# A change to a kernel

A Trainium2 kernel in Tile. Each change is traced through the code before it is run; then its result is given, and at the end why.

## The kernel

This version passes the check below. Parts that the changes do not touch are left out, as marked.

~~~python
import math
from contextlib import ExitStack
import concourse.bass as bass
import concourse.tile as tile
from concourse import bass_isa, mybir
from concourse._compat import with_exitstack
from concourse.masks import make_identity
F32 = mybir.dt.float32
BF16 = mybir.dt.bfloat16
I32 = mybir.dt.int32
AF = mybir.ActivationFunctionType
ALU = mybir.AluOpType
AX = mybir.AxisListType
PSUM = bass.MemoryType.PSUM
P = 128
HALF = 512
# ... lines 17 to 23 left out
class Buf:
    def __init__(self, pool, name):
        self.pool, self.name = pool, name
        self.place = None
        self.used = 0.0
        self.left = 0
        self.parts = {}
    @property
    def t(self):
        return self.place.tile
class Place:
    def __init__(self, tile):
        self.tile = tile
        self.holder = None
        self.free = 0.0
class Step:
    def __init__(self, engine, us, due, emit, lag):
        self.engine, self.us, self.due, self.emit, self.lag = engine, us, due, emit, lag
        self.waits = 0
        self.next = []
        self.bufs = []
        self.ready = 0.0
# ... lines 46 to 52 stand in the diff
        self.turns = {}
    def pool(self, name, tiles, in_turn=False):
        self.places[name] = [Place(t) for t in tiles]
        if in_turn:
            self.turns[name] = []
    def step(self, engine, us, due, emit, reads=(), writes=(), lag=None, holds=(), floor=0.0):
        s = Step(engine, us, due, emit, self.LAG if lag is None else lag)
        s.ready = floor
        for buf in holds:
            s.bufs.append(buf)
            buf.left += 1
        follows = set()
        for keys, writing in ((reads, False), (writes, True)):
            for key in keys:
                buf, part = key if isinstance(key, tuple) else (key, None)
                if buf not in s.bufs:
                    s.bufs.append(buf)
                    buf.left += 1
                buf.parts.setdefault(part, [None, []])
                for p, (writer, readers) in buf.parts.items():
                    if part is None or p is None or p == part:
                        if writer:
                            follows.add(writer)
                        if writing:
                            follows.update(readers)
        for keys, writing in ((reads, False), (writes, True)):
            for key in keys:
                buf, part = key if isinstance(key, tuple) else (key, None)
                if writing:
                    for p in list(buf.parts):
                        if part is None or p == part:
                            buf.parts[p] = [s, []]
                else:
                    buf.parts[part][1].append(s)
        follows.discard(s)
        s.waits = len(follows)
        for f in follows:
            f.next.append(s)
        self.steps.append(s)
    def start(self, s, now):
        t = max(s.ready, now)
        wanted = {}
        for buf in s.bufs:
            if buf.place is None:
                wanted[buf.pool] = wanted.get(buf.pool, 0) + 1
        for pool, count in wanted.items():
            if pool in self.turns and any(b.place is None and b not in s.bufs for b in self.turns[pool][:count]):
                return None
            free = sorted(p.free for p in self.places[pool] if p.holder is None)
# ... lines 102 to 105 left out
    def run(self):
        now = {}
        for pool, turns in self.turns.items():
# ... lines 109 to 113 left out
            turns.extend(sorted(first, key=first.get))
# ... lines 115 to 121 left out
        left = len(self.steps)
        while left:
# ... lines 124 to 126 left out
            limit = dues[-1].due + self.AHEAD
            for engine, steps in open_steps.items():
                starts = [(self.start(s, now[engine]), s) for s in steps if s.due <= limit]
                starts = [(t, s) for t, s in starts if t is not None]
                if starts:
                    first = min(t for t, _ in starts) + 0.05
                    t, s = min(((t, s) for t, s in starts if t <= first), key=lambda x: x[1].due)
                    if best is None or t < best[0]:
# ... lines 135 to 137 left out
            for buf in s.bufs:
                if buf.place is None:
                    buf.place = min((p for p in self.places[buf.pool] if p.holder is None), key=lambda p: p.free)
                    buf.place.holder = buf
                    if buf.pool in self.turns:
                        self.turns[buf.pool].remove(buf)
# ... lines 144 to 179 left out
):
    nc = tc.nc
    B, N, F = x.shape
    NB = N // P
    HB = NB // 2
    H1, _, D1 = w1.shape
    H3, _, D3 = w3.shape
    assert F == P and N == 2 * HALF and NB == 8
    assert (H1, D1, H3, D3) == (8, 16, 4, 32) and w0.shape[1] == P and w2.shape[1:] == (P, P)
    G1 = 4
    S3 = 1.0 / math.sqrt(D3)
    SLOT = 2 * P
    W1 = D1 + 1
    W3 = D3 + 1
    F8 = mybir.dt.float8e5
    PAD1 = 32 - W1
    PAD3 = 64 - W3
    const = ctx.enter_context(tc.tile_pool(name="bconst", bufs=1))
# ... lines 198 to 202 left out
    ident = const.tile([P, P], F32, name="b_ident")
    make_identity(nc, ident)
    far = const.tile([P, P], BF16, name="far")
    nc.vector.tensor_scalar(far, ident, -FAR, None, ALU.mult)
    neg_half = const.tile([P, NB], F32, name="b_neg_half")
    nc.gpsimd.memset(neg_half, -0.5)
    neg_one = const.tile([P, 1], F32, name="neg_one")
    nc.gpsimd.memset(neg_one, -1.0)
    w0c = const.tile([P, P + 3], F32, name="w0c")
    w1c = const.tile([P, P + 2 * H1], F32, name="w1c")
    w2c = const.tile([P, 2 * P], F32, name="w2c")
    w3c = const.tile([P, P], F32, name="w3c")
    nc.sync.dma_start(out=w0c[:, :P], in_=w0)
    nc.sync.dma_start(out=w1c[:, :P].rearrange("p (h o) -> p h o", h=H1), in_=w1.rearrange("h f o -> f h o"))
    nc.sync.dma_start(out=w2c[:, P:], in_=w2[1])
    nc.sync.dma_start(out=w3c.rearrange("p (h d) -> p h d", h=H3), in_=w3.rearrange("h f d -> f h d"))
    rows = {}
    for name, row in (("gamma", gamma), ("beta", beta)):
        rows[name] = const.tile([P, P], F32, name=f"b_{name}_bc")
        nc.sync.dma_start(out=rows[name], in_=row.partition_broadcast(P))
    bias = const.tile([3, P], BF16, name="bias")
    ones = const.tile([3, P], BF16, name="ones")
    nc.vector.memset(ones, 1.0)
    with tc.tile_pool(name="bprep", bufs=1) as prep:
        left = prep.tile([1, P], F32, name="b_left")
        nc.sync.dma_start(out=left, in_=self_b.rearrange("(o f) -> o f", o=1))
        for n in range(3):
# ... lines 230 to 232 left out
            nc.sync.dma_start(out=bias[n : n + 1, :], in_=part)
# ... lines 234 to 237 left out
        nc.vector.tensor_copy(w2c[:, :P], pt[:, :P])
# ... lines 239 to 241 left out
            in_=a0.rearrange("k o -> (k o)").partition_broadcast(P),
        )
        t0 = prep.tile([P, 2, P], F32, name="b_t0")
        nc.vector.tensor_tensor(t0, a0_bc, w0c[:, :P].unsqueeze(1).to_broadcast([P, 2, P]), ALU.mult)
        nc.vector.tensor_reduce(w0c[:, P : P + 2], t0, AX.X, ALU.add)
        nc.vector.memset(w0c[:, P + 2 :], -1.0 / F)
        a1_bc = prep.tile([P, H1, 2, D1], F32, name="b_a1_bc")
        nc.sync.dma_start(
            out=a1_bc.rearrange("p h k d -> p (h k d)"),
            in_=a1.rearrange("h k o -> (h k o)").partition_broadcast(P),
        )
        t1 = prep.tile([P, 2, H1, D1], F32, name="b_t1")
        for k in range(2):
            nc.vector.tensor_tensor(
# ... lines 256 to 262 stand in the diff
    def places(pool, count, shape, dtype=F32):
        tiles = [sbuf.tile(shape, dtype, name=f"{pool}_{n}") for n in range(count)]
        plan.pool(pool, tiles)
        return tiles
    def little(pool, shape):
        if pool not in plan.places:
            places(pool, 2, shape)
        return Buf(pool, pool)
    plan.pool("wk", wks)
    plan.pool("acc1", acc1s, in_turn=True)
    plan.pool("first", [None])
# ... lines 274 to 280 stand in the diff
    places("x0", 1, [P, NB, P])
    places("x1", 2, [P, NB, P])
    places("x2", 2, [P, NB, P])
    places("x3", 2, [P, NB, P])
    places("xTc", 2, [P, HALF])
# ... lines 286 to 298 stand in the diff
        nc.vector.memset(t[:, :, P : P + 2], 1.0)
# ... lines 300 to 305 stand in the diff
    def products(xT, w, due, into, us, row=None):
        out = Buf("wk", "products")
        cols = w.shape[1]
# ... lines 309 to 317 stand in the diff
                    lhsT=xT.t[:, k * P : (k + 1) * P],
                    rhs=w,
                    start=row is None,
                    stop=row is None or k % 2 == 1,
                    skip_group_check=row is not None,
                )
        step("PE", us, due, emit, [xT], [out], holds=[into])
        return out, lambda: out.t.rearrange("p (k c) -> p k c", c=SLOT)[:, :, :cols]
    def turned(x_nat, chunk, due):
        pt, xT = Buf("wk", "pt"), Buf("xTc", "xTc")
        step(
            "PE", 0.5, due, lambda: transposes(pt.t, [x_nat.t[:, chunk * HB + k, :] for k in range(HB)]),
            [(x_nat, chunk), xT], [pt],
        )
        step("ACT", 0.47, due, lambda: nc.scalar.copy(xT.t, pt.t[:, :HALF]), [pt], [xT])
# ... lines 333 to 337 left out
    def sums(y, half, tot, due):
        ks = slice(half * HB, (half + 1) * HB)
        step(
            "DVE", 0.62, due, lambda: nc.vector.tensor_reduce(tot.t[:, ks], y.t[:, ks, :], AX.X, ALU.add),
            [(y, half)], [(tot, half)],
        )
    def layernorm(y, tot, due, rest=None):
        off, squared, rstd, shift = (little(n, [P, NB]) for n in ("off", "squared", "rstd", "shift"))
        junk = little("junk", [P, P])
        def minus_mean():
            if rest:
                nc.vector.scalar_tensor_tensor(
                    off.t, in0=tot.t, scalar=-1.0 / F, in1=rest.t, op0=ALU.mult, op1=ALU.add
                )
            else:
                nc.vector.tensor_scalar(off.t, tot.t, -1.0 / F, None, ALU.mult)
        step("DVE", 0.1, due, minus_mean, [tot, rest] if rest else [tot], [off])
        def square(pair):
            for k in (2 * pair, 2 * pair + 1):
                nc.scalar.activation(
                    junk.t, y.t[:, k, :], AF.Square, bias=off.t[:, k : k + 1], accum_out=squared.t[:, k : k + 1]
# ... lines 359 to 365 stand in the diff
            "DVE", 0.1, due,
            lambda: nc.vector.tensor_scalar(rstd.t, squared.t, 1.0 / F, EPS, ALU.mult, ALU.add), [squared], [rstd],
        )
        step(
            "POOL", 2.3, due, lambda: nc.gpsimd.tensor_tensor(rstd.t, rstd.t, neg_half, ALU.pow), [], [rstd], lag=0.3
        )
        due += 3
        step(
            "DVE", 0.1, due, lambda: nc.vector.tensor_tensor(shift.t, off.t, rstd.t, ALU.mult), [off, rstd], [shift]
        )
        def apply(pair):
            for k in (2 * pair, 2 * pair + 1):
                nc.scalar.activation(
                    y.t[:, k, :], y.t[:, k, :], AF.Identity, bias=shift.t[:, k : k + 1], scale=rstd.t[:, k : k + 1]
                )
        for pair in range(4):
            step("ACT", 0.77, due + pair, lambda pair=pair: apply(pair), [shift, rstd], [(y, pair // 2)])
    def rows_everywhere(r, flat, count, due):
        pt, rT = Buf("wk", "pt"), Buf("rT", "rT")
        kept = Buf(f"rows{int(count > 1)}", "rows")
        step(
            "PE", 0.2, due, lambda: nc.tensor.transpose(pt.t[: count * NB, :P], flat(r.t), ident), [r, rT], [pt]
        )
        step("ACT", 0.2, due, lambda: nc.scalar.copy(rT.t[: count * NB, :], pt.t[: count * NB, :P]), [pt], [rT])
# ... lines 390 to 397 left out
    graphs = [{} for _ in range(B)]
    def before0(b, due):
        G = graphs[b]
        G["m"] = [Buf("m", f"m_{b}_{j}") for j in range(NB)]
        for j, m in enumerate(G["m"]):
# ... lines 403 to 407 left out
        x0 = G["x"] = Buf("x0", f"x0_{b}")
        hd = G["hd"] = Buf("hd", f"hd_{b}")
        mean = G["mean"] = little("mean", [P, NB, 1])
        for chunk in range(2):
            xT = Buf("xT0", "xT0")
# ... lines 413 to 419 left out
            ps, view = products(xT, w0c, due, hd, 0.93)
            step(
                "ACT", 0.5, due,
                lambda view=view, chunk=chunk: nc.scalar.copy(
                    hd.t[:, chunk * HB : (chunk + 1) * HB, : P + 2], view()[:, :, : P + 2]
# ... lines 425 to 427 left out
            step(
                "ACT", 0.12, due,
                lambda view=view, chunk=chunk: nc.scalar.copy(
                    mean.t[:, chunk * HB : (chunk + 1) * HB, :], view()[:, :, P + 2 :]
# ... lines 432 to 436 left out
        step("DVE", 0.1, due, lambda: nc.vector.tensor_reduce(top.t, hd.t[:, :, P + 1], AX.X, ALU.max), [hd], [top])
        most = over_partitions(top, bass_isa.ReduceOp.max, [P, 1], due)
        rel, r, q = little("rel0", [P, NB]), little("r0", [P, NB]), little("q0", [P, NB])
        G["q0"] = q
        due += 4
        step(
            "DVE", 0.15, due,
            lambda: nc.vector.tensor_scalar(r.t, hd.t[:, :, P], most.t, 0.0, ALU.add, ALU.max), [hd, most], [r],
        )
        step(
            "DVE", 0.15, due,
# ... lines 448 to 451 left out
        R0 = G["R0"] = Buf("R", f"R0_{b}")
# ... lines 453 to 460 left out
        def scaled(pair):
            for k in (2 * pair, 2 * pair + 1):
                nc.scalar.activation(hd.t[:, k, :P], hd.t[:, k, :P], AF.Copy, scale=hd.t[:, k, P : P + 1])
        for pair in range(4):
            step("ACT", 0.6, due + pair, lambda pair=pair: scaled(pair), [], [(hd, pair)])
        step("SP", 2.0, due, lambda: nc.sync.dma_start(out=x0.t, in_=natural(x[b])), [], [x0], lag=2.5)
    def layer0(b, due):
        G = graphs[b]
        hd, R0, q, m = G["hd"], G["R0"], G["q0"], G["m"]
        y = G["x1"] = Buf("x1", f"x1_{b}")
        tot = little("tot", [P, NB])
        for half in range(2):
            cols = slice(half * HALF, (half + 1) * HALF)
            av = [Buf("acc1", f"av0_{n}") for n in range(2)]
# ... lines 475 to 483 left out
            def weighted(j, z, av=av):
                for k in range(HB):
                    at = (j % 2) * HALF + k * P
                    nc.tensor.matmul(
# ... lines 488 to 492 left out
                        skip_group_check=True,
# ... lines 494 to 500 left out
            for n in range(2):
                rd = little("rd0", [P, 2, 1])
                def share(n=n, rd=rd, half=half, av=av):
                    for k in range(2):
                        nc.scalar.activation(
# ... lines 506 to 509 left out
                            accum_out=tot.t[:, half * HB + 2 * n + k : half * HB + 2 * n + k + 1],
# ... lines 511 to 527 left out
    def before1(b, due):
        G = graphs[b]
        x1 = G["x1"]
        hh = G["hh1"] = Buf("hh1", f"hh1_{b}")
        e = little("e1", [P, NB, 2 * H1])
        def heads():
            return hh.t[:, :, : H1 * W1].rearrange("p k (h c) -> p k h c", c=W1)
        for chunk in range(2):
            ks = slice(chunk * HB, (chunk + 1) * HB)
            xT = turned(x1, chunk, due + chunk)
            ps, view = products(xT, w1c, due + chunk, hh, 1.0)
# ... lines 539 to 591 left out
        step(
            "DVE", 1.14, due,
            lambda: nc.vector.tensor_tensor(
                heads()[:, :, :, :D1],
                heads()[:, :, :, :D1],
                heads()[:, :, :, D1:].to_broadcast([P, NB, H1, D1]),
                ALU.mult,
            ),
            [], [hh],
        )
    def layer1(b, due, span):
        G = graphs[b]
        hh, q, m = G["hh1"], G["q1"], G["m"]
        x2 = G["x2"] = Buf("x2", f"x2_{b}")
        for g in range(2):
            av = [Buf("acc1", f"av1_{half}") for half in range(2)]
            first = Buf("first", "first")
            def weights(j, c, z, g=g):
                h = g * G1 + c
                nc.vector.scalar_tensor_tensor(
                    z.t, in0=G["R"][h].t, scalar=q.t[:, j, h : h + 1], in1=m[j].t, op0=ALU.max, op1=ALU.mult
                )
            def weighted(j, half, zs, g=g, av=av):
                for c in reversed(range(G1)):
                    at = W1 * (g * G1 + c)
                    nc.tensor.matmul(
                        av[half].t[32 * c : 32 * c + 32, :],
                        lhsT=hh.t[:, j, at : at + 32],
                        rhs=zs[c].t[:, half * HALF : (half + 1) * HALF],
# ... lines 621 to 623 left out
            for j in range(NB):
                at = due + span * (g * NB + j) / (2 * NB)
                zs = [Buf("z", f"z1_{j}_{c}") for c in range(G1)]
                for c, z in enumerate(zs):
                    step(
                        "DVE", 1.195, at + span * c / (2 * NB * G1),
                        lambda j=j, c=c, z=z, f=weights: f(j, c, z), [G["R"][g * G1 + c], q, m[j]], [z],
                        holds=av if j else [first],
                    )
                for half in range(2):
                    step(
                        "PE", 0.95, at + span / (2 * NB),
                        lambda j=j, half=half, zs=zs, f=weighted: f(j, half, zs), [*zs, hh], [av[half]],
                        holds=[] if j else [first],
                    )
            at = due + span * (g + 1) / 2
            oT, pt, rd = Buf("oT1", "oT1"), Buf("wk", "pb1"), little("rd1", [P, NB, G1, 1])
            for half in range(2):
                step(
                    "ACT", 0.47, at,
                    lambda half=half, oT=oT, av=av: nc.scalar.copy(
                        oT.t[:, half * HALF : (half + 1) * HALF], av[half].t
                    ),
                    [av[half]], [(oT, half)],
                )
            step(
                "PE", 0.93, at,
# ... lines 651 to 654 left out
            step(
                "DVE", 0.36, at,
                lambda pn=pn, rd=rd: nc.vector.reciprocal(rd.t, pn()[:, :, :, D1 : D1 + 1]), [pt], [rd],
            )
            step(
                "DVE", 0.6, at,
                lambda pn=pn, rd=rd, g=g: nc.vector.tensor_tensor(
                    x2.t.rearrange("p k (h d) -> p k h d", h=H1)[:, :, g * G1 : (g + 1) * G1, :],
                    pn()[:, :, :, :D1],
                    rd.t.to_broadcast([P, NB, G1, D1]),
                    ALU.mult,
                ),
                [pt, rd], [x2],
            )
    def last1(b, due):
        G = graphs[b]
        o, x1, e = G["x2"], G["x1"], Buf("oT1", "e")
        step(
            "ACT", 1.0, due, lambda: nc.scalar.activation(e.t, o.t.rearrange("p k f -> p (k f)"), AF.Exp), [o], [e]
        )
        step(
            "DVE", 1.14, due,
            lambda: nc.vector.scalar_tensor_tensor(o.t, in0=o.t, scalar=0.0, in1=x1.t, op0=ALU.max, op1=ALU.add),
            [x1], [o],
        )
        step(
            "DVE", 1.14, due,
            lambda: nc.vector.scalar_tensor_tensor(o.t, in0=blocks(e.t), scalar=1.0, in1=o.t, op0=ALU.min, op1=ALU.add),
            [e], [o],
        )
        tot = little("tot", [P, NB])
        for half in range(2):
            sums(o, half, tot, due)
        layernorm(o, tot, due + 3)
    def layer2(b, due):
        G = graphs[b]
        x2, m = G["x2"], G["m"]
        total = G["x3"] = Buf("x3", f"x3_{b}")
        y2 = Buf("y2", "y2")
        first, second, third = slice(0, P), slice(P + 2, 2 * P + 2), slice(2 * P + 2, 3 * P + 2)
# ... lines 695 to 701 stand in the diff
                "ACT", 0.47, at, lambda ks=ks, view=view: nc.scalar.copy(y2.t[:, ks, first], view()[:, :, P:]),
                [ps], [(y2, chunk)],
            )
            step(
                "DVE", 0.6, at,
                lambda ks=ks, view=view, rest=rest: nc.vector.tensor_tensor(
                    rest.t, view()[:, :, P:], y2.t[:, ks, first], ALU.subtract
                ),
                [ps, (y2, chunk)], [rest],
            )
            step(
                "ACT", 0.48, at, lambda ks=ks, view=view: nc.scalar.copy(total.t[:, ks, :], view()[:, :, :P]),
                [ps], [(total, chunk)],
            )
            step(
                "ACT", 0.52, at, lambda ks=ks, rest=rest: nc.scalar.copy(y2.t[:, ks, second], rest.t),
                [rest], [(y2, chunk)],
            )
            step(
                "DVE", 0.6, at,
                lambda ks=ks, rest=rest: nc.vector.tensor_tensor(
                    y2.t[:, ks, third], rest.t, y2.t[:, ks, second], ALU.subtract
                ),
                [rest], [(y2, chunk)],
            )
        due += 8
        tot = little("tot", [P, NB])
        for half in range(2):
            ps = Buf("wk", "av2")
            def summed(k, half=half, ps=ps):
                rows_i = slice((half * HB + k) * P, (half * HB + k + 1) * P)
                for j in range(NB):
                    for n, part in enumerate((slice(0, P + 1), second, third)):
                        nc.tensor.matmul(
                            ps.t[:, k * SLOT : k * SLOT + part.stop - part.start],
                            lhsT=m[j].t[:, rows_i],
                            rhs=y2.t[:, j, part],
                            start=j == 0 and n == 0,
                            stop=j == NB - 1 and n == 2,
                            skip_group_check=True,
                        )
            for k in range(HB):
                step("PE", 1.35, due + 8 * half + 2 * k, lambda k=k, f=summed: f(k), [*m, y2], [ps])
            at = due + 8 * half + 8
            deg = degrees[:, b * NB + half * HB : b * NB + (half + 1) * HB, :]
            rd = little("rd2", [P, HB, 1])
            def means(half=half, ps=ps, deg=deg, rd=rd, tot=tot):
                each = ps.t.rearrange("p (k c) -> p k c", c=SLOT)
                nc.vector.tensor_scalar(deg, each[:, :, P : P + 1], 1e-6, None, ALU.max)
                nc.vector.reciprocal(rd.t, deg)
                for k in range(HB):
                    at = half * HB + k
                    nc.vector.scalar_tensor_tensor(
                        total.t[:, at, :],
                        in0=each[:, k, :P],
                        scalar=rd.t[:, k, :],
                        in1=total.t[:, at, :],
                        op0=ALU.mult,
# ... lines 760 to 787 stand in the diff
            [], [total],
        )
        step(
            "DVE", 1.14, due,
            lambda: nc.vector.scalar_tensor_tensor(
                total.t, in0=total.t, scalar=0.0, in1=x2.t, op0=ALU.max, op1=ALU.add
            ),
            [x2], [total],
        )
        tot = little("tot", [P, NB])
        for half in range(2):
            sums(total, half, tot, due + 3)
        layernorm(total, tot, due + 4)
# ... lines 801 to 847 stand in the diff
        step("DVE", 1.35, due, largest, [sq], [norms, bound])
        most = over_partitions(bound, bass_isa.ReduceOp.max, [P, 1], due)
        def lowered():
            nc.vector.tensor_scalar(low.t, most.t, -S3, EXP_ROOM, ALU.mult, ALU.add)
            nc.vector.tensor_scalar(low.t, low.t, 0.0, None, ALU.min)
# ... lines 853 to 897 stand in the diff
                    )
            for j in range(NB):
# ... lines 900 to 907 stand in the diff
                            zs[g].t.rearrange("p h n -> p (h n)"), sc[g].t, AF.Exp, bias=low.t, scale=S3
# ... lines 909 to 918 stand in the diff
            for g in range(2):
                step(
                    "ACT", 0.48, at,
                    lambda g=g, oT=oT, av=av: nc.scalar.copy(oT.t[:, g * HALF : (g + 1) * HALF], av[g].t),
                    [av[g]], [(oT, g)],
                )
            step(
                "PE", 0.93, at,
                lambda oT=oT, pt=pt: transposes(pt.t, [oT.t[:, k * P : (k + 1) * P] for k in range(NB)]),
                [oT], [pt],
            )
            def share(pt=pt, rd=rd, o=o):
                pn = blocks(pt.t).rearrange("p m (c w) -> p m c w", c=2)
                nc.vector.reciprocal(rd.t, pn[:, :, :, D3 : D3 + 1])
                for g in range(2):
                    of_g = slice(g * HB, (g + 1) * HB)
                    nc.vector.tensor_tensor(
                        o.t.rearrange("p k (h d) -> p k h d", h=H3)[:, :, 2 * g : 2 * g + 2, :],
                        pn[:, of_g, :, :D3],
                        rd.t[:, of_g].to_broadcast([P, HB, 2, D3]),
                        ALU.mult,
                    )
            step("DVE", 1.07, at, share, [pt], [rd, o])
            ks = slice(half * HB, (half + 1) * HB)
            step(
                "DVE", 0.6, at,
                lambda ks=ks, o=o: nc.vector.tensor_tensor(x3.t[:, ks, :], x3.t[:, ks, :], o.t, ALU.add),
                [o], [(x3, half)],
            )
# ... lines 948 to 964 stand in the diff
    nc.vector.tensor_reduce(both[:, 0:1], squares, AX.X, ALU.add)
    nc.vector.tensor_reduce(both[:, 1:2], degrees.rearrange("p n c -> p (n c)"), AX.X, ALU.add)
    more = const.tile([P, 1], F32, name="b_more")
    nc.vector.tensor_tensor(more, both[:, 0:1], both[:, 1:2], ALU.add)
    nc.vector.tensor_scalar(more, more, -float(B * NB * N), None, ALU.add)
    nc.gpsimd.partition_all_reduce(more, more, P, bass_isa.ReduceOp.add)
    nc.vector.tensor_scalar(wrong, more, 0.5, 0.0, ALU.is_le, ALU.is_equal)
@with_exitstack
def tile_general(
    ctx: ExitStack,
    tc: tile.TileContext,
    x: bass.AP,
    adjT: bass.AP,
# ... lines 978 to 988 left out
):
    nc = tc.nc
    B, N, F = x.shape
    NB = N // P
    HB = NB // 2
    H1, _, D1 = w1.shape
    H3, _, D3 = w3.shape
    R = w2.shape[0]
    assert F == P and N == 2 * HALF and NB == 8
    assert (H1, D1, H3, D3) == (8, 16, 4, 32) and w0.shape[1] == P and w2.shape[1:] == (P, P)
    G1 = 4
    S3 = 1.0 / math.sqrt(D3)
    const = ctx.enter_context(tc.tile_pool(name="const", bufs=1))
    dram = ctx.enter_context(tc.tile_pool(name="dram", bufs=1, space=bass.MemoryType.DRAM))
    wk_pool = ctx.enter_context(tc.tile_pool(name="wk", bufs=2, space=PSUM))
    acc1_pool = ctx.enter_context(tc.tile_pool(name="acc1", bufs=2, space=PSUM))
    acc_pool = ctx.enter_context(tc.tile_pool(name="acc", bufs=2, space=PSUM))
# ... lines 1006 to 1009 left out
    ident = const.tile([P, P], F32, name="ident")
    make_identity(nc, ident)
    neg_half = const.tile([P, NB], F32, name="neg_half")
    nc.gpsimd.memset(neg_half, -0.5)
    w0_sb = const.tile([P, P], F32, name="w0_sb")
    nc.sync.dma_start(out=w0_sb, in_=w0)
    w1_sb = const.tile([P, H1, D1], F32, name="w1_sb")
    nc.sync.dma_start(out=w1_sb, in_=w1.rearrange("h f o -> f h o"))
    w2_sb = const.tile([P, R - 1, P], F32, name="w2_sb")
    nc.sync.dma_start(out=w2_sb, in_=w2[1:R].rearrange("r f d -> f r d"))
    w3_sb = const.tile([P, H3, D3], F32, name="w3_sb")
    nc.sync.dma_start(out=w3_sb, in_=w3.rearrange("h f d -> f h d"))
    rows = {}
    for name, row in (("b", self_b), ("gamma", gamma), ("beta", beta)):
        rows[name] = const.tile([P, P], F32, name=f"{name}_bc")
        nc.sync.dma_start(out=rows[name], in_=row.partition_broadcast(P))
    self_wT = const.tile([P, P], F32, name="self_wT")
    wa0 = const.tile([P, 2], F32, name="wa0")
    wa1 = const.tile([P, 2 * H1], F32, name="wa1")
    with tc.tile_pool(name="prep", bufs=1) as prep:
# ... lines 1030 to 1040 left out
        nc.vector.tensor_tensor(t0, a0_bc, w0_sb.unsqueeze(1).to_broadcast([P, 2, P]), ALU.mult)
# ... lines 1042 to 1048 left out
        for k in range(2):
            nc.vector.tensor_tensor(t1[:, k], a1_bc[:, :, k, :], w1_sb, ALU.mult)
        nc.vector.tensor_reduce(wa1, t1.rearrange("p k h d -> p (k h) d"), AX.X, ALU.add)
    wa0_bc = const.tile([P, P], F32, name="wa0_bc")
    nc.vector.tensor_copy(wa0_bc, wa0[:, 0:1].to_broadcast([P, P]))
    wa1_bc = const.tile([P, H1, P], F32, name="wa1_bc")
    nc.vector.tensor_copy(wa1_bc, wa1[:, :H1].unsqueeze(2).to_broadcast([P, H1, P]))
    largest = const.tile([P, B * NB], F32, name="largest")
    cmax = const.tile([P, 1], F32, name="cmax")
# ... lines 1058 to 1063 left out
        xT = pool.tile([P, N], F32, **({"tag": "xT"} | where), name=f"xT_{name}")
# ... lines 1065 to 1067 left out
        ps = psum2(f"ps_{tag}")
# ... lines 1069 to 1074 left out
        ps = psum2(f"ps_{tag}")
# ... lines 1076 to 1086 left out
    def spread(lhsT, xT, tag):
        ps = psum2(f"ps_{tag}")
        for h in range(2):
            cols = slice(h * HALF, (h + 1) * HALF)
# ... lines 1091 to 1112 left out
    with (
        tc.tile_pool(name="adj0", bufs=2 * NB) as adj_pool,
        tc.tile_pool(name="p0", bufs=2) as p_pool,
        tc.tile_pool(name="sb0", bufs=2) as sb,
        tc.tile_pool(name="sm0", bufs=2) as small,
    ):
        def layer0(b):
# ... lines 1120 to 1156 left out
            for k0 in range(0, NB, 2):
# ... lines 1158 to 1168 left out
                rd = small.tile([P, 2, 1], F32, tag="rd0", name=f"rd0_{b}_{k0}")
# ... lines 1170 to 1184 left out
    sb = ctx.enter_context(tc.tile_pool(name="sb", bufs=2))
    nat1 = ctx.enter_context(tc.tile_pool(name="nat1", bufs=3))
    nat = ctx.enter_context(tc.tile_pool(name="nat", bufs=4))
    zp = ctx.enter_context(tc.tile_pool(name="z", bufs=5))
    small = ctx.enter_context(tc.tile_pool(name="sm", bufs=2))
    def lowered(bound, tag):
        low = small.tile([P, 1], F32, tag=f"low{tag[0]}", name=f"low_{tag}")
# ... lines 1192 to 1196 left out
        for g, ps in enumerate(av):
# ... lines 1198 to 1203 left out
    def layer1(b, got):
        x1 = nat1.tile([P, NB, P], F32, tag="nat", name=f"x1in_{b}")
        nc.sync.dma_start(out=x1, in_=natural(x1_hbm[b]))
        xT = transposed(sb, x1, f"1_{b}", tag="xT1", bufs=1)
# ... lines 1208 to 1215 left out
        low = lowered(bound, f"1_{b}")
        h = project(xT, w1_sb.rearrange("p h o -> p (h o)"), f"h1_{b}")
        hh = sb.tile([P, NB, H1, 2 * D1], F32, tag="hh", name=f"hh1_{b}")
# ... lines 1219 to 1222 left out
        for half in range(2):
            cols = slice(half * HALF, (half + 1) * HALF)
# ... lines 1225 to 1240 left out
            av = [psum1(acc1_pool, f"av1_{b}_{half}_{g}") for g in range(2)]
            def weighted(j, g, z):
# ... lines 1243 to 1288 left out
            rd = small.tile([P, 2 * HB, G1, 1], F32, tag="rd1", name=f"rd1_{b}_{half}")
# ... lines 1290 to 1306 left out
    def layer2(b, x2, kind, got):
        xT = transposed(sb, x2, f"2_{b}")
        total = nat.tile([P, NB, P], F32, tag="nat", name=f"total_{b}")
# ... lines 1310 to 1314 left out
            y = sb.tile([P, NB, 3 * P + 2], BF16, tag="y2", name=f"y2_{b}_{r}")
# ... lines 1316 to 1329 left out
        def add_means(r, half, parts, mask):
            for k0 in range(0, HB, 2):
# ... lines 1332 to 1344 left out
                rd = small.tile([P, 2, 1], F32, tag="rd2", name=f"rd2_{b}_{r}_{half}_{k0}")
# ... lines 1346 to 1368 left out
    def layer3(b, x3, kind):
        xT = transposed(sb, x3, f"3_{b}")
        w = w3_sb.rearrange("p h d -> p (h d)")
        wh = project(xT, w, f"wh_{b}").rearrange("p k (h d) -> p k h d", h=H3)
        hh = sb.tile([P, NB, H3, 2 * D3], F32, tag="hh", name=f"hh3_{b}")
        nc.vector.tensor_copy(hh[:, :, :, :D3], wh)
        nc.gpsimd.memset(hh[:, :, :, D3:], 1.0)
        sq = nat.tile([P, NB, H3, D3], F32, tag="nat", name=f"sq_{b}")
# ... lines 1377 to 1383 left out
        low = lowered(bound, f"3_{b}")
        whT = sb.tile([P, N], F32, tag="whT", bufs=1, name=f"whT_{b}")
        nc.scalar.copy(whT, spread(w, xT, f"whT_{b}"))
        o = nat.tile([P, NB, H3, D3], F32, tag="nat", name=f"o3_{b}")
        for half in range(2):
            cols = slice(half * HALF, (half + 1) * HALF)
            av = [psum1(acc_pool, f"av3_{b}_{half}_{g}") for g in range(2)]
            def weighted(j, z):
# ... lines 1392 to 1401 left out
            for j in range(NB):
                z = zp.tile([P, H3, HALF], F32, tag="z", name=f"z3_{b}_{half}_{j}")
                for g in range(2):
                    sc = psum2(f"sc_{b}_{half}_{j}_{g}")
                    for n in range(2):
                        rows_h = slice((2 * g + n) * D3, (2 * g + n + 1) * D3)
# ... lines 1408 to 1431 left out
            rd = small.tile([P, 2 * HB, 2, 1], F32, tag="rd3", name=f"rd3_{b}_{half}")
# ... lines 1433 to 1493 left out
    xT = given("xT", x.transpose(0, 2, 1))
# ... lines 1495 to 1499 left out
~~~

## The check

Each version is built for the chip and then run in the instruction-level simulator with its race detector on. The run must end, and the outputs must be finite and agree with the reference within bounds. A version can fail by a data race, a semaphore race, a deadlock, NaN or inf, wrong values, a read of memory that it has not written, or a refusal by the build. The simulator fills memory that was never written with NaN and refuses most reads of bytes that still belong to an earlier tile. Tile gives a tile its slot at its first write; tiles of one tag take their slots in the order in which the code first writes them, while other ready work may be reordered; a deadlock over slots is found when the kernel is built. The race detector takes semaphore waits and drains, with what follows from them, as order. Queue order serves between TensorE's matmuls and transposes, except in the row-tile case below; on another engine it does not order a compute instruction's write after an earlier compute instruction's read, whatever the distance. It also counts as data races, when nothing orders them, two engines on one PSUM bank and 32-partition quadrant, reads included; two matmuls from different row tiles of one tiling mode into one bank and quadrant; and two Pool instructions in which different Q7 cores both read or both write the same 16 partitions, the cores being counted from each operand's start partition. A wait on an engine's compute instruction covers its earlier compute instructions. Most reads of SBUF or PSUM bytes last written under another tensor's name are refused, padding included.

## Change 1, to the kernel above

~~~diff
--- before.py
+++ after.py
@@ -46,7 +46,7 @@
         self.done = False
 class Plan:
     LAG = 0.2
-    AHEAD = 342.0
+    AHEAD = 321.0
     def __init__(self):
         self.steps = []
         self.places = {}
@@ -256,7 +256,7 @@
                 t1[:, k], a1_bc[:, :, k, :], w1c[:, :P].rearrange("p (h o) -> p h o", h=H1), ALU.mult
             )
         nc.vector.tensor_reduce(w1c[:, P:], t1.rearrange("p k h d -> p (k h) d"), AX.X, ALU.add)
-    squares = const.tile([P, B * NB], F32, name="squares")
+    squares = const.tile([P, B * NB * 2], F32, name="squares")
     degrees = const.tile([P, B * NB, 1], F32, name="degrees")
     sbuf = ctx.enter_context(tc.tile_pool(name="bsbuf", bufs=1))
     plan = Plan()
@@ -274,7 +274,7 @@
     plan.pool("acc3", acc3s)
     places("m", 7 * HB, [P, N], F8)
     places("R", 7, [P, N])
-    places("z", 10, [P, N])
+    places("z", 8, [P, N])
     places("z3", 4, [P, 2, HALF])
     places("oT1", 1, [P, N])
     places("oT3", 1, [P, N])
@@ -286,13 +286,15 @@
     places("xT0", 2, [P, HALF])
     places("rest", 1, [P, HB, P])
     places("rT", 1, [H1 * NB, P])
-    places("whT", 2, [P, N])
+    places("whT", 3, [P, HALF])
+    places("turn", 3, [P, HALF])
+    places("gap", 6, [P, HALF], BF16)
     for n in range(2):
         plan.pool(f"rows{n}", [dram.tile([(1, H1)[n], N], F32, name=f"rows{n}_{m}") for m in range(2)])
     places("hd", 1, [P, NB, P + 2])
     for t in places("hh1", 2, [P, NB, H1 * W1 + PAD1]):
         nc.vector.memset(t[:, :, H1 * W1 :], 0.0)
-    for t in places("hh3", 2, [P, NB, H3 * W3 + PAD3]):
+    for t in places("hh3", 3, [P, HB, H3 * W3 + PAD3]):
         nc.vector.memset(t[:, :, : H3 * W3].rearrange("p k (h c) -> p k h c", c=W3)[:, :, :, D3:], 1.0)
         nc.vector.memset(t[:, :, H3 * W3 :], 0.0)
     for t in places("y2", 1, [P, NB, 3 * P + 2], BF16):
@@ -300,6 +302,8 @@
     step = plan.step
     def blocks(t):
         return t.rearrange("p (k c) -> p k c", k=NB)
+    def blocks_of(t):
+        return t.rearrange("p (k c) -> p k c", c=P)
     def transposes(pt, parts):
         for k, part in enumerate(parts):
             nc.tensor.transpose(pt[:, k * P : (k + 1) * P], part, ident)
@@ -309,9 +313,14 @@
         def emit():
             for k in range(HB):
                 at = k * SLOT
-                if row is not None:
+                if row is not None and k % 2 == 0:
                     nc.tensor.matmul(
-                        out.t[:, at : at + P], lhsT=ones, rhs=row, start=k % 2 == 0, stop=False, skip_group_check=True
+                        out.t[:, at : at + 2 * SLOT].rearrange("p (k c) -> p k c", k=2)[:, :, :P],
+                        lhsT=ones,
+                        rhs=row.unsqueeze(1).to_broadcast([3, 2, P]),
+                        start=True,
+                        stop=False,
+                        skip_group_check=True,
                     )
                 nc.tensor.matmul(
                     out.t[:, at : at + cols],
@@ -359,7 +368,7 @@
                 )
         for pair in range(4):
             step(
-                "ACT", 0.8, due + pair, lambda pair=pair: square(pair), [off, (y, pair // 2)], [(squared, pair), junk]
+                "ACT", 1.05, due + pair, lambda pair=pair: square(pair), [off, (y, pair // 2)], [(squared, pair), junk]
             )
         due += 4
         step(
@@ -695,7 +704,7 @@
         for chunk in range(2):
             ks = slice(chunk * HB, (chunk + 1) * HB)
             xT = turned(x2, chunk, due + chunk)
-            ps, view = products(xT, w2c, due + chunk, y2, 2.3, bias)
+            ps, view = products(xT, w2c, due + chunk, y2, 2.4, bias)
             rest = Buf("rest", "rest")
             at = due + 2 + chunk
             step(
@@ -760,28 +769,19 @@
                         op1=ALU.add,
                         accum_out=tot.t[:, at : at + 1],
                     )
-            step("DVE", 1.4, at, means, [ps], [rd, (total, half), (tot, half)])
+            step("DVE", 1.55, at, means, [ps], [rd, (total, half), (tot, half)])
         due += 18
-        for j in range(NB):
-            at = b * NB + j
-            step(
-                "ACT", 1.13, due + 20 + 2 * j,
-                lambda j=j, at=at: nc.scalar.activation(
-                    m[j].t, m[j].t, AF.Square, bias=neg_one, accum_out=squares[:, at : at + 1], saturate=False
-                ),
-                [], [m[j]],
-            )
         layernorm(total, tot, due)
         due += 12
         step(
-            "DVE", 1.14, due,
+            "DVE", 1.25, due,
             lambda: nc.vector.tensor_tensor(
                 total.t, total.t, rows["gamma"].unsqueeze(1).to_broadcast([P, NB, P]), ALU.mult
             ),
             [], [total],
         )
         step(
-            "DVE", 1.14, due,
+            "DVE", 1.25, due,
             lambda: nc.vector.tensor_tensor(
                 total.t, total.t, rows["beta"].unsqueeze(1).to_broadcast([P, NB, P]), ALU.add
             ),
@@ -801,47 +801,57 @@
     def before3(b, due):
         G = graphs[b]
         x3 = G["x3"]
-        hh = G["hh3"] = Buf("hh3", f"hh3_{b}")
-        whT = G["whT"] = Buf("whT", f"whT_{b}")
-        def heads():
+        hhs = G["hh3"] = [Buf("hh3", f"hh3_{b}_{n}") for n in range(2)]
+        whTs = G["whT"] = [Buf("whT", f"whT_{b}_{n}") for n in range(2)]
+        turns = G["turn"] = [Buf("turn", f"turn_{b}_{n}") for n in range(2)]
+        def heads(hh):
             return hh.t[:, :, : H3 * W3].rearrange("p k (h c) -> p k h c", c=W3)[:, :, :, :D3]
         for chunk in range(2):
             xT, ps = turned(x3, chunk, due + chunk), Buf("wk", "h3")
-            at = slice(chunk * HALF, (chunk + 1) * HALF)
-            step(
-                "PE", 0.87, due + chunk,
+            hh, whT, turn = hhs[chunk], whTs[chunk], turns[chunk]
+            step(
+                "PE", 0.96, due + chunk,
                 lambda xT=xT, ps=ps: nc.tensor.matmul(ps.t[:, :HALF], lhsT=w3c, rhs=xT.t, start=True, stop=True),
-                [xT], [(ps, 0)], holds=[hh, whT],
-            )
-            step(
-                "ACT", 0.48, due + chunk, lambda at=at, ps=ps: nc.scalar.copy(whT.t[:, at], ps.t[:, :HALF]),
-                [(ps, 0)], [(whT, chunk)],
-            )
+                [xT], [(ps, 0)], holds=[hh, whT, turn],
+            )
+            step(
+                "ACT", 0.48, due + chunk, lambda whT=whT, ps=ps: nc.scalar.copy(whT.t, ps.t[:, :HALF]),
+                [(ps, 0)], [whT],
+            )
+            def turned_groups(turn=turn, ps=ps):
+                for h in range(H3):
+                    rows_h = slice(h * D3, (h + 1) * D3)
+                    into = blocks_of(turn.t[rows_h, :])
+                    of = blocks_of(ps.t[rows_h, :HALF])
+                    nc.scalar.copy(into[:, :, h * D3 :], of[:, :, : P - h * D3])
+                    if h:
+                        nc.scalar.copy(into[:, :, : h * D3], of[:, :, P - h * D3 :])
+            step("ACT", 2.6, due + chunk, turned_groups, [(ps, 0)], [turn])
             step(
                 "PE", 0.5, due + chunk,
-                lambda chunk=chunk, ps=ps: transposes(
-                    ps.t[:, HALF:], [whT.t[:, (chunk * HB + k) * P : (chunk * HB + k + 1) * P] for k in range(HB)]
+                lambda turn=turn, ps=ps: transposes(
+                    ps.t[:, HALF:], [turn.t[:, k * P : (k + 1) * P] for k in range(HB)]
                 ),
-                [(whT, chunk)], [(ps, 1)],
+                [turn], [(ps, 1)],
             )
             step(
                 "ACT", 0.48, due + chunk,
-                lambda chunk=chunk, ps=ps: nc.scalar.copy(
-                    heads()[:, chunk * HB : (chunk + 1) * HB],
-                    ps.t[:, HALF:].rearrange("p (k h d) -> p k h d", k=HB, h=H3),
+                lambda hh=hh, ps=ps: nc.scalar.copy(
+                    heads(hh), ps.t[:, HALF:].rearrange("p (k h d) -> p k h d", k=HB, h=H3)
                 ),
-                [(ps, 1)], [(hh, chunk)],
+                [(ps, 1)], [hh],
             )
         due += 5
         sq, norms, bound = Buf("oT3", "sq"), little("norms", [P, NB * H3]), little("bound", [P, 1])
         low = G["low"] = little("low", [P, 1])
-        step(
-            "ACT", 1.0, due,
-            lambda: nc.scalar.activation(
-                sq.t.rearrange("p (k h d) -> p k h d", k=NB, h=H3), heads(), AF.Square
-            ),
-            [hh], [sq],
-        )
+        for n, hh in enumerate(hhs):
+            step(
+                "ACT", 0.48, due,
+                lambda n=n, hh=hh: nc.scalar.activation(
+                    sq.t.rearrange("p (c k h d) -> p c k h d", c=2, k=HB, h=H3)[:, n], heads(hh), AF.Square
+                ),
+                [hh], [(sq, n)],
+            )
         def largest():
             nc.vector.tensor_reduce(norms.t, sq.t.rearrange("p (n d) -> p n d", d=D3), AX.X, ALU.add)
             nc.vector.tensor_reduce(bound.t, norms.t, AX.X, ALU.max)
@@ -853,45 +863,44 @@
         step("DVE", 0.15, due + 4, lowered, [most], [low])
     def layer3(b, due, span):
         G = graphs[b]
-        x3, gaps, whT, low, hh = G["x3"], G["m"], G["whT"], G["low"], G["hh3"]
+        x3, m, whTs, turns, low, hhs = G["x3"], G["m"], G["whT"], G["turn"], G["low"], G["hh3"]
         tot = little("tot", [P, NB])
-        lowered = 2 if b < B - 2 else 0
         for half in range(2):
             cols = slice(half * HALF, (half + 1) * HALF)
             av = [Buf("acc3", f"av3_{g}") for g in range(2)]
-            def scores(j, sc, cols=cols):
-                for h in range(lowered):
-                    nc.tensor.matmul(
-                        sc[0].t[:, h * HALF : (h + 1) * HALF],
-                        lhsT=far,
-                        rhs=gaps[j].t[:, cols],
-                        start=True,
-                        stop=False,
-                    )
+            def missing(j, gap, half=half, cols=cols):
+                at = (b * NB + j) * 2 + half
+                nc.scalar.activation(
+                    gap.t, m[j].t[:, cols], AF.Square, bias=neg_one, accum_out=squares[:, at : at + 1], saturate=False
+                )
+            def scores(j, gap, sc, whT=whTs[half]):
+                for h in range(H3):
+                    for r in range(4):
+                        rows_r, c = slice(r * 32, (r + 1) * 32), (r + h) % 4
+                        nc.tensor.matmul(
+                            sc[h // 2].t[c * 32 : (c + 1) * 32, (h % 2) * HALF : (h % 2 + 1) * HALF],
+                            lhsT=far[rows_r, rows_r],
+                            rhs=gap.t[rows_r, :],
+                            start=True,
+                            stop=False,
+                            skip_group_check=True,
+                        )
                 for h in range(H3):
                     rows_h = slice(h * D3, (h + 1) * D3)
                     nc.tensor.matmul(
                         sc[h // 2].t[:, (h % 2) * HALF : (h % 2 + 1) * HALF],
-                        lhsT=whT.t[rows_h, j * P : (j + 1) * P],
-                        rhs=whT.t[rows_h, cols],
-                        start=h >= lowered,
+                        lhsT=turns[j // HB].t[rows_h, j % HB * P : (j % HB + 1) * P],
+                        rhs=whT.t[rows_h, :],
+                        start=False,
                         stop=True,
+                        skip_group_check=True,
                     )
-            def masked(j, z, cols=cols):
-                nc.vector.scalar_tensor_tensor(
-                    z.t,
-                    in0=gaps[j].t[:, cols].unsqueeze(1).to_broadcast([P, 2, HALF]),
-                    scalar=0.0,
-                    in1=z.t,
-                    op0=ALU.is_equal,
-                    op1=ALU.mult,
-                )
             def weighted(j, g, z, av=av):
                 for h in range(2):
                     at = W3 * (2 * g + h)
                     nc.tensor.matmul(
                         av[g].t[64 * h : 64 * h + 64, :],
-                        lhsT=hh.t[:, j, at : at + 64],
+                        lhsT=hhs[j // HB].t[:, j % HB, at : at + 64],
                         rhs=z.t[:, h, :],
                         start=j == 0,
                         stop=j == NB - 1,
@@ -900,8 +909,13 @@
                 at = due + span * (half * NB + j) / (2 * NB)
                 sc = [Buf("wk", f"sc_{g}") for g in range(2)]
                 zs = [Buf("z3", f"z3_{g}") for g in range(2)]
-                step("PE", 1.07 + 0.27 * lowered, at, lambda j=j, sc=sc, f=scores: f(j, sc), [gaps[j], whT, low], sc)
-                for g in (1, 0):
+                gap = Buf("gap", "gap")
+                step("ACT", 0.68, at - 8, lambda j=j, gap=gap, f=missing: f(j, gap), [m[j]], [gap])
+                step(
+                    "PE", 1.4, at, lambda j=j, gap=gap, sc=sc, f=scores: f(j, gap, sc),
+                    [gap, whTs[half], turns[j // HB], low], sc,
+                )
+                for g in (0, 1):
                     step(
                         "ACT", 1.0, at,
                         lambda g=g, sc=sc, zs=zs: nc.scalar.activation(
@@ -909,10 +923,8 @@
                         ),
                         [sc[g], low], [zs[g]],
                     )
-                for z in zs[lowered // 2 :]:
-                    step("DVE", 1.14, at, lambda j=j, z=z, f=masked: f(j, z), [gaps[j]], [z])
                 for g in (0, 1):
-                    step("PE", 0.94, at, lambda j=j, g=g, z=zs[g], f=weighted: f(j, g, z), [zs[g], hh], [av[g]])
+                    step("PE", 0.96, at, lambda j=j, g=g, z=zs[g], f=weighted: f(j, g, z), [zs[g], hhs[j // HB]], [av[g]])
             at = due + span * (half + 1) / 2
             oT, pt, rd = Buf("oT3", "oT3"), Buf("wk", "pb3"), little("rd3", [P, 2 * HB, 2, 1])
             o = Buf("rest", "o3")
@@ -948,17 +960,17 @@
             sums(x3, half, tot, at)
         layernorm(x3, tot, due + span + 2)
         step("SP", 2.0, due + span + 10, lambda: nc.sync.dma_start(out=natural(out[b]), in_=x3.t), [x3], [], lag=2.5)
-    PERIOD = 134.3
+    PERIOD = 128.9
     for b in range(B):
         at = b * PERIOD
-        before0(b, at - 58)
+        before0(b, at - 53)
         layer0(b, at)
-        before1(b, at - 115)
-        layer1(b, at + 87, 128)
-        last1(b, at + 233)
-        layer2(b, at + 234)
-        before3(b, at + 293)
-        layer3(b, at + 310, 131)
+        before1(b, at - 70)
+        layer1(b, at + 104, 94)
+        last1(b, at + 216)
+        layer2(b, at + 228)
+        before3(b, at + 248)
+        layer3(b, at + 299, 136)
     with tc.manual_schedule():
         plan.run()
     both = const.tile([P, 2], F32, name="b_both")
~~~

### Trace

1. Hunks, in the diff's order:
- `AHEAD` 342 to 321: planner window.
- `squares` becomes `[P, B*NB*2]`.
- `z` 10 to 8 places.
- `whT` 3 of `[P, HALF]`; new `turn` 3 of `[P, HALF]` and `gap` 6 in BF16; `hh3` 3 of `[P, HB, 163]`.
- `blocks_of` added.
- `products`: one bias matmul per bank over the first 128 columns of two slots.
- Cost figures in `layernorm`, `layer2`.
- `layer2`: in-place Square of `m` removed.
- `before3`: per-chunk buffers and rotated copy `turn`.
- `layer3`: `gap` by ACT, sixteen 32x32 masking matmuls into `sc`, DVE masking removed.
- Schedule constants.

2. `squares`. `at = (b * NB + j) * 2 + half` gives 0 first and `B*NB*2 - 1` last. Every column is written once by `accum_out`, before `tensor_reduce(both[:, 0:1], squares, ...)`. Summing over 512 columns twice equals the old 1024-column sum, so the binary test is unchanged.

3. Space per partition. `z` -8192. `whT` 2x4096 to 3x2048: -2048. `turn` +6144. `gap` 6x1024: +6144. `hh3` 2x8x163x4 = 10432 to 3x4x163x4 = 7824: -2608. Net -560 bytes, plus 32*B for `squares`. The total cannot be formed; growth is small.

4. `products`. For k=0 the output is columns 0:512 viewed as [128,2,256] cut to [128,2,128]; for k=2 it is 512:1024. Each is one 2 KiB bank. rhs is [3,2,128], a step-0 read, 256 moving columns. Does `start=True` once per bank suffice? It clears the bank's bits and sets those of columns 0:128 and 256:384. The k=0 product (`start=False`, 256 columns) adds on 0:128 and overwrites 128:256; k=1 does the same at 256. This is the accumulate-or-overwrite rule of the Trainium skill's PSUM page. Values are as before.

5. `turn`. For head h, rows 32h:32h+32, `into[:, :, 32h:] = of[:, :, :128-32h]` and `into[:, :, :32h] = of[:, :, 128-32h:]`. Position p holds key (p-32h) mod 128. h=0 is one full copy; h=3 is 32 columns at 96, then 96 columns from 32. All 128 partitions and 512 columns are written. Start partitions are 0/32/64/96. `transposes` writes `ps.t[:, HALF:]`, the second bank, while ACT reads the first: no bank conflict.

6. `hh`. After the transpose, row p, head h is key (p-32h) mod 128. The ones column and padding are memset in each of the three tiles under its own name, and only `:D3` is copied over. `weighted` at h=3 reads 99:163, inside 163.

7. Masking. For head h, strip r writes quadrant `c = (r+h)%4` of bank h with -FAR times gap rows 32r.. . Row 32c+i then belongs to key 32r+i; by step 5, p=32(r+h)+i gives the same key. For h=3, r=2: c=1, p=32+i, key (32-96) mod 128 = 64 = 32r. The rotations agree. Queries: `whTs[half]` holds chunk `half`, matching `cols` in `gap`. Keys: `turns[j//HB]` at `j%HB`, correct for j=0, 5 and 7.

8. Row tiles: do two row tiles meet in one bank and quadrant? For h=0 the quadrants are 0,1,2,3; for h=1 1,2,3,0 in the next bank; for h=3 3,0,1,2. All sixteen bank-quadrant pairs differ. Then head h writes 128 columns from row tile h into bank h, meeting strips from other row tiles. That is 32x128 against 32x32, so not one tiling mode; the stated conflict names one mode. The four head products use four banks, so they do not meet either. Whether queue order is accepted between these two modes across row positions is the least certain point; K=3 followed by K=128 in `products` is a milder instance of a mode change.

9. Bits. Each strip starts with `start=True`, which clears only its own quadrant of the bank, then sets all 512 columns. The head product with `start=False` adds everywhere. Other quadrants' partial data survive, since zero regions are per quadrant.

10. `gap`. m is 0 or 1, so (m-1)^2 is 1 or 0, exact in BF16. `m` is now never overwritten, so layers 1 and 2 may read it while ACT does. The removed DVE mask relied on gap zero; -FAR in all heads now does what it did for heads 0 and 1 of earlier graphs. FAR's line is left out, but its use is unchanged. Operands `far` and `gap` are both BF16 on the same partitions. `saturate=False` with a BF16 output is new; nothing printed forbids it.

11. Pools: could the plan lock? `sq` part 0 now takes the only `oT3` place when `hhs[0]` is ready, while part 1 waits for `hhs[1]`, which needs a third-plus-one place freed by layer3 of the earlier graph. If part 0 ran before that graph's half-0 copy into `oT3`, acc3 could not be freed: a cycle. Dues: the half-0 copy is at 299+68=367. Graph b+1's x3 needs its layernorm, whose last apply steps are due about 129+280=409. After 367 half 1 already owns acc3, and `turn[0]`, `hh[0]` are released after j=3, about 401, without `oT3`. About 40 us of slack keeps the cycle open.

12. `gap` places: six, taken on ACT by lowest due among ready steps. They depend only on `m`, so earlier graphs come first and scores of j always find theirs. `z` with 8 holds two groups of four; `first` admits one early group only. `turn` and `whT` are taken together with `hh` in one step's `holds`, so no partial grab occurs. The planner's unseen lines cannot be judged.

13. Weighing: no certain fault was found. The riskiest access is the head product over quadrants written by other row tiles, closed by the differing tile shapes. Second is the `oT3` cycle, avoided by timing. The forecast is a pass.

Verdict before the run: it passes the check (chance of passing: 75 in 100).

### Result

The version passed the check.

## Why change 1 passed

A near version was refused by the build:

~~~text
ValueError: Not enough space for pool "bsbuf" with 209.40625 kb per partition, max_allocated=0 in MemoryType.SB. There was 201.84375 kb per partition left
  Pool allocated at kernel.py:261
  line 1507, in kernel: tile_adj_resnorm(tc, *args, xT=xT)
~~~

From that version to this one (the hunks that bear on the fault; 6 others are left out):

~~~diff
--- before.py
+++ after.py
@@ -257,5 +257,5 @@
             )
         nc.vector.tensor_reduce(w1c[:, P:], t1.rearrange("p k h d -> p (k h) d"), AX.X, ALU.add)
-    squares = const.tile([P, B * NB], F32, name="squares")
+    squares = const.tile([P, B * NB * 2], F32, name="squares")
     degrees = const.tile([P, B * NB, 1], F32, name="degrees")
     sbuf = ctx.enter_context(tc.tile_pool(name="bsbuf", bufs=1))
@@ -275,5 +275,5 @@
     places("m", 7 * HB, [P, N], F8)
     places("R", 7, [P, N])
-    places("z", 10, [P, N])
+    places("z", 8, [P, N])
     places("z3", 4, [P, 2, HALF])
     places("oT1", 1, [P, N])
@@ -287,6 +287,7 @@
     places("rest", 1, [P, HB, P])
     places("rT", 1, [H1 * NB, P])
-    places("whT", 2, [P, N])
-    places("turn", 2, [P, N])
+    places("whT", 3, [P, HALF])
+    places("turn", 3, [P, HALF])
+    places("gap", 6, [P, HALF], BF16)
     for n in range(2):
         plan.pool(f"rows{n}", [dram.tile([(1, H1)[n], N], F32, name=f"rows{n}_{m}") for m in range(2)])
@@ -294,5 +295,5 @@
     for t in places("hh1", 2, [P, NB, H1 * W1 + PAD1]):
         nc.vector.memset(t[:, :, H1 * W1 :], 0.0)
-    for t in places("hh3", 2, [P, NB, H3 * W3 + PAD3]):
+    for t in places("hh3", 3, [P, HB, H3 * W3 + PAD3]):
         nc.vector.memset(t[:, :, : H3 * W3].rearrange("p k (h c) -> p k h c", c=W3)[:, :, :, D3:], 1.0)
         nc.vector.memset(t[:, :, H3 * W3 :], 0.0)
@@ -810,55 +802,55 @@
         G = graphs[b]
         x3 = G["x3"]
-        hh = G["hh3"] = Buf("hh3", f"hh3_{b}")
-        whT = G["whT"] = Buf("whT", f"whT_{b}")
-        turn = G["turn"] = Buf("turn", f"turn_{b}")
-        def heads():
+        hhs = G["hh3"] = [Buf("hh3", f"hh3_{b}_{n}") for n in range(2)]
+        whTs = G["whT"] = [Buf("whT", f"whT_{b}_{n}") for n in range(2)]
+        turns = G["turn"] = [Buf("turn", f"turn_{b}_{n}") for n in range(2)]
+        def heads(hh):
             return hh.t[:, :, : H3 * W3].rearrange("p k (h c) -> p k h c", c=W3)[:, :, :, :D3]
         for chunk in range(2):
             xT, ps = turned(x3, chunk, due + chunk), Buf("wk", "h3")
-            at = slice(chunk * HALF, (chunk + 1) * HALF)
-            step(
-                "PE", 0.87, due + chunk,
+            hh, whT, turn = hhs[chunk], whTs[chunk], turns[chunk]
+            step(
+                "PE", 0.96, due + chunk,
                 lambda xT=xT, ps=ps: nc.tensor.matmul(ps.t[:, :HALF], lhsT=w3c, rhs=xT.t, start=True, stop=True),
                 [xT], [(ps, 0)], holds=[hh, whT, turn],
             )
             step(
-                "ACT", 0.48, due + chunk, lambda at=at, ps=ps: nc.scalar.copy(whT.t[:, at], ps.t[:, :HALF]),
-                [(ps, 0)], [(whT, chunk)],
-            )
-            def turned_groups(at=at, ps=ps):
+                "ACT", 0.48, due + chunk, lambda whT=whT, ps=ps: nc.scalar.copy(whT.t, ps.t[:, :HALF]),
+                [(ps, 0)], [whT],
+            )
+            def turned_groups(turn=turn, ps=ps):
                 for h in range(H3):
                     rows_h = slice(h * D3, (h + 1) * D3)
-                    into = blocks_of(turn.t[rows_h, at])
+                    into = blocks_of(turn.t[rows_h, :])
                     of = blocks_of(ps.t[rows_h, :HALF])
                     nc.scalar.copy(into[:, :, h * D3 :], of[:, :, : P - h * D3])
                     if h:
                         nc.scalar.copy(into[:, :, : h * D3], of[:, :, P - h * D3 :])
-            step("ACT", 2.6, due + chunk, turned_groups, [(ps, 0)], [(turn, chunk)])
+            step("ACT", 2.6, due + chunk, turned_groups, [(ps, 0)], [turn])
             step(
                 "PE", 0.5, due + chunk,
-                lambda chunk=chunk, ps=ps: transposes(
-                    ps.t[:, HALF:], [turn.t[:, (chunk * HB + k) * P : (chunk * HB + k + 1) * P] for k in range(HB)]
+                lambda turn=turn, ps=ps: transposes(
+                    ps.t[:, HALF:], [turn.t[:, k * P : (k + 1) * P] for k in range(HB)]
                 ),
-                [(turn, chunk)], [(ps, 1)],
+                [turn], [(ps, 1)],
             )
             step(
                 "ACT", 0.48, due + chunk,
-                lambda chunk=chunk, ps=ps: nc.scalar.copy(
-                    heads()[:, chunk * HB : (chunk + 1) * HB],
-                    ps.t[:, HALF:].rearrange("p (k h d) -> p k h d", k=HB, h=H3),
+                lambda hh=hh, ps=ps: nc.scalar.copy(
+                    heads(hh), ps.t[:, HALF:].rearrange("p (k h d) -> p k h d", k=HB, h=H3)
                 ),
-                [(ps, 1)], [(hh, chunk)],
+                [(ps, 1)], [hh],
             )
         due += 5
         sq, norms, bound = Buf("oT3", "sq"), little("norms", [P, NB * H3]), little("bound", [P, 1])
         low = G["low"] = little("low", [P, 1])
-        step(
-            "ACT", 1.0, due,
-            lambda: nc.scalar.activation(
-                sq.t.rearrange("p (k h d) -> p k h d", k=NB, h=H3), heads(), AF.Square
-            ),
-            [hh], [sq],
-        )
+        for n, hh in enumerate(hhs):
+            step(
+                "ACT", 0.48, due,
+                lambda n=n, hh=hh: nc.scalar.activation(
+                    sq.t.rearrange("p (c k h d) -> p c k h d", c=2, k=HB, h=H3)[:, n], heads(hh), AF.Square
+                ),
+                [hh], [(sq, n)],
+            )
         def largest():
             nc.vector.tensor_reduce(norms.t, sq.t.rearrange("p (n d) -> p n d", d=D3), AX.X, ALU.add)
@@ -913,5 +910,10 @@
                 sc = [Buf("wk", f"sc_{g}") for g in range(2)]
                 zs = [Buf("z3", f"z3_{g}") for g in range(2)]
-                step("PE", 1.4, at, lambda j=j, sc=sc, f=scores: f(j, sc), [gaps[j], whT, turn, low], sc)
+                gap = Buf("gap", "gap")
+                step("ACT", 0.68, at - 8, lambda j=j, gap=gap, f=missing: f(j, gap), [m[j]], [gap])
+                step(
+                    "PE", 1.4, at, lambda j=j, gap=gap, sc=sc, f=scores: f(j, gap, sc),
+                    [gap, whTs[half], turns[j // HB], low], sc,
+                )
                 for g in (0, 1):
                     step(
~~~

The space in `bsbuf` is where it could most easily have broken. The message states the rule: the pool must fit what is left per partition. The near version asked for 209.40625 KiB (214432 bytes) with 201.84375 KiB (206688 bytes) left, 7744 too many.

From there to this version, in bytes per partition: `places("z", 8, [P, N])` saves 8192, `whT` 2048, `turn` 2048 and `hh3` 2608 (10432 to 7824), while `gap` adds 6144. The net is -8752, giving 205680; rounding each `hh3` tile from 2608 to 2624 bytes makes it 205728. `squares`, outside the pool, takes 32*B more, so 960 bytes less 32*B stay free. B is not printed; the passing build shows that it fits.

With `z` still at 10 the sum would be 213920 and the build would refuse (not run). So the smaller `z` pool decides, and the halved `turn` and `whT` places, with chunked `hh3`, pay for all of `gap` (6704 bytes saved, 6656 with the rounding, against 6144). Taking `z`, `whT`, `turn` and `hh3` back to the kernel before the change, without `turn` and `gap`, gives 206240 bytes, 448 under the near version's limit.

The smaller pools also had to leave the planner able to finish, which the pass shows.

On a chip. No chip run of this version is shown, and a pass in the simulator leaves that open.

The trace in hindsight. The forecast was right. Step 3 decided it: its net of -560 bytes against the passing kernel is correct without rounding (-512 with it), so only `squares`, 32*B, could cost space. It did not weigh this as the main risk, and step 13 put the row tiles first.

Step 11 is false in one number: "released after j=3, about 401". In half 1, j=3 is due at 299 + 136*11/16 = 392.5; about 401 is j=4. The conclusion survives.

The pass settles, for the simulator, the doubts on mixed tile shapes in step 8, the BF16 output with `saturate=False` in step 10 and the `oT3` cycle in step 11. Steps 11 and 12 rested partly on left-out planner lines, step 10 on the left-out `FAR`.

To carry over. When a change adds places to a nearly full SBUF pool, sum count times bytes per partition for every resized place against the last version known to fit, and include constants that grow outside the pool.
